# A change to a kernel

A Trainium2 kernel in Tile for eight cores. Each change is traced through the code before it is run; then its result is given, and at the end why.

## The inputs

From the reference program:

~~~python
kernel_name = 'mk_adj_seq_d1_adj_r2_ac45ef'
_drawn_inputs = setup_float32
def setup_float32(seed: int=0):
    np.random.seed(seed)
    _w = jnp.asarray
    def _rec_inputs():
        import jax
        import jax.numpy as jnp
        _gk = jax.random.key(0)
        x = -0.0005207 + 1.001 * jax.random.normal(jax.random.fold_in(_gk, 1), (8, 2048, 128), jnp.float32)
        _w = (1.0 + jnp.arange(2048, dtype=jnp.float32)) ** (-0.5)
        _w = _w / _w.mean()
        _pij = jnp.clip(0.000976562 * _w[:, None] * _w[None, :], 0.0, 1.0)
        _a = jax.random.uniform(jax.random.fold_in(_gk, 2), (8, 2048, 2048)) < _pij
        _a = jnp.logical_or(_a, jnp.eye(2048, dtype=bool))
        _af = _a.astype(jnp.float32)
        _af = _af * jax.random.uniform(jax.random.fold_in(_gk, 3), (8, 2048, 2048), jnp.float32, 0.05, 1)
        adj = _af
        return (x, adj)
    x, adj = _rec_inputs()
    def _L0_gnn_setup():
        import jax, jax.numpy as jnp
        import numpy as np
        ALPHA = 0.2
        key = jax.random.key(0)
        ks = jax.random.split(key, 6)
        B, N, F_IN, F_OUT = (4, 2048, 128, 128)
        return {'input': jax.random.normal(ks[0], (B, N, F_IN), dtype=jnp.float32), 'adj': jax.random.uniform(ks[1], (B, N, N), dtype=jnp.float32), 'W': jax.random.normal(ks[2], (F_IN, F_OUT), dtype=jnp.float32) * (np.sqrt(2.0) / np.sqrt(F_IN)), 'a1': jax.random.normal(ks[3], (F_OUT, 1), dtype=jnp.float32) * 0.1, 'a2': jax.random.normal(ks[4], (F_OUT, 1), dtype=jnp.float32) * 0.1, 'bias': jax.random.normal(ks[5], (N, F_OUT), dtype=jnp.float32) * 0.02}
    _L0_gnn_all = _L0_gnn_setup()
    _L0_gnn_in = {k: v for k, v in _L0_gnn_all.items() if k in ('W', 'a1', 'a2', 'bias')}
    del _L0_gnn_all
    return {'x': x, 'adj': adj, 'L0_gnn_W': _L0_gnn_in['W'], 'L0_gnn_a1': _L0_gnn_in['a1'], 'L0_gnn_a2': _L0_gnn_in['a2'], 'L0_gnn_bias': _L0_gnn_in['bias']}
def setup_float32(seed=0):
    import zlib
    import numpy as np
    out = dict(_drawn_inputs(seed))
    spreads = {}
    factors = {'L0_gnn_a1': 3.197, 'L0_gnn_a2': 2.793, 'L0_gnn_bias': 2.837}
    for name, (base, spread) in spreads.items():
        noise = np.random.default_rng([zlib.crc32(name.encode()), seed]).standard_normal(out[name].shape)
        drawn = base * np.exp(spread * noise) if base else spread * noise
        out[name] = jnp.asarray(drawn.astype(out[name].dtype))
    for name, factor in factors.items():
        out[name] = (out[name] * factor).astype(out[name].dtype)
    return out
def setup_inputs():
    return {k: jnp.asarray(v).astype(jnp.bfloat16) for k, v in setup_float32(0).items()}
~~~

## The kernel

This version passes the check below.

~~~python
from contextlib import ExitStack
from concourse import mybir, bass
from concourse.masks import make_identity
from concourse.replica_groups import get_cc_xor_peer_info
B, N, F = 8, 2048, 128
P = 128
NT = N // P
NC, CW = 4, 512
BF = mybir.dt.bfloat16
FH = mybir.dt.float16
F32 = mybir.dt.float32
ACT = mybir.ActivationFunctionType
ALU = mybir.AluOpType
AX = mybir.AxisListType
ET = mybir.EngineType
KIND = "RRTRTTRTTTTTTTTT"
ADD = "BBDPMPMMPMDPPPDP"
XHAT = "AADDADDDDADDDDDD"
ORDER = ("u0 u1 u3 t0 f0 p0 p1 u7 u2 h0 u4 s0 d2 s1 u5 z0 u6 p2 u8 p3 z1 r0 t6 u9 r2 x0 p4 x1 u11 p5 u14 p6 r4 x2 u12 "
         "p7 x3 u10 r6 x4 p8 x5 p9 d10 x6 r8 p10 u13 r9 x7 p11 x8 x9 p12 u15 d14 r11 p13 x10 p14 x11 r13 x12 x13 p15 r14 x14 z15 r15 x15")
POOL = "a3 a3 m7 m4 a5 a5 m6 m9 a8 a11 a8 a12 a12 a11 a13 a13 a15 a15"
GATE = [-1, -1, -1, 0, 1, 2, 3, 4, 4, 6, 6, 6, 6, 8]
PRE_AFTER, BIAS_BEFORE = 10, 14
UBUFS, HALVED = 8, 3
Z_MAX = 1e25
def input_shard_spec():
    return {
        "x": (("core_a", "core_b", "hbm"), None, None),
        "adj": (("core_a", "core_b", "hbm"), None, None),
    }
def safe_y(tc, nc, epool, wpool, spool, adj_v, xT, hj, wsp, f2, ident, wz, y, scratch, base_rows):
    H = N // 2
    f1 = [epool.tile([P, H], F32, name=f"f1f{h}", tag="u") for h in range(2)]
    for c in range(4):
        for h in range(2):
            nc.tensor.matmul(y[c][:], lhsT=wsp[:, 0, h:h + 1].to_broadcast([P, P]), rhs=xT[:, 512 * c:512 * c + 512],
                             start=(h == 0), stop=(h == 1))
        nc.vector.tensor_copy(out=f1[c // 2][:, 512 * (c % 2):512 * (c % 2) + 512], in_=y[c][:])
    for c in range(4):
        base_rows(c)
    rows = epool.tile([P, NT, P], BF, name="rows", tag="u")
    e = [epool.tile([P, H], F32, name=f"ef{h}", tag="u") for h in range(2)]
    Pt = wpool.tile([P, N], BF, name="Pf", tag="Pt", bufs=5)
    m = spool.tile([P, 4], F32, name="m")
    z = spool.tile([P, 4], F32, name="zf")
    g = spool.tile([P, 1], F32, name="gf")
    xs = spool.tile([P, F], BF, name="xsf")
    xh = spool.tile([P, F], BF, name="xf", bufs=1)
    with tc.For_i(0, NT, 1) as i:
        nc.scalar.dma_start(out=rows[:], in_=adj_v[:, :, bass.ds(i * P, P)])
        nc.vector.tensor_copy(out=g[:], in_=f2[:, bass.ds(i, 1)])
        nc.vector.tensor_copy(out=xs[:], in_=hj[:, bass.ds(i * F, F)])
        for h in range(2):
            nc.vector.tensor_scalar(out=e[h][:], in0=f1[h][:], scalar1=g[:], scalar2=None, op0=ALU.add)
            nc.vector.scalar_tensor_tensor(out=e[h][:], in0=e[h][:], scalar=0.2, in1=e[h][:], op0=ALU.mult, op1=ALU.max)
            a = scratch[:].bitcast(BF)
            for t in range(8):
                nc.tensor.transpose(a[:, t * P:(t + 1) * P], rows[:, 8 * h + t, :], ident[:])
            nc.vector.tensor_tensor(out=e[h][:], in0=a, in1=e[h][:], op=ALU.mult)
            nc.vector.tensor_reduce(out=m[:, h:h + 1], in_=e[h][:], axis=AX.X, op=ALU.max)
        nc.vector.tensor_tensor(out=m[:, 2:3], in0=m[:, 0:1], in1=m[:, 1:2], op=ALU.max)
        nc.vector.tensor_scalar(out=m[:, 3:4], in0=m[:, 2:3], scalar1=-1.0, scalar2=None, op0=ALU.mult)
        for h in range(2):
            nc.scalar.activation(out=Pt[:, H * h:H * h + H], in_=e[h][:], func=ACT.Exp, bias=m[:, 3:4], accum_out=z[:, h:h + 1])
        nc.vector.tensor_tensor(out=z[:, 2:3], in0=z[:, 0:1], in1=z[:, 1:2], op=ALU.add)
        nc.vector.reciprocal(out=z[:, 3:4], in_=z[:, 2:3])
        nc.vector.tensor_scalar(out=xh[:], in0=xs[:], scalar1=z[:, 3:4], scalar2=None, op0=ALU.mult)
        for c in range(4):
            for k in range(4):
                nc.tensor.matmul(y[c][:, k * P:(k + 1) * P], lhsT=Pt[:, 512 * c + k:512 * c + 512:4], rhs=xh[:],
                                 start=False, stop=False, skip_group_check=True)
    for c in range(4):
        nc.tensor.matmul(y[c][:], lhsT=wz[:, 0:P], rhs=wz[:], start=False, stop=True, skip_group_check=True)
def kernel(tc, ins, outs):
    nc = tc.nc
    x, adj = ins["x"], ins["adj"]
    W, a1, a2, bias = ins["L0_gnn_W"], ins["L0_gnn_a1"], ins["L0_gnn_a2"], ins["L0_gnn_bias"]
    out = outs[0]
    with ExitStack() as stack:
        cpool = stack.enter_context(tc.sbuf_pool(name="const", bufs=1))
        epool = stack.enter_context(tc.sbuf_pool(name="ework", bufs=UBUFS))
        wpool = stack.enter_context(tc.sbuf_pool(name="work", bufs=3))
        spool = stack.enter_context(tc.sbuf_pool(name="small", bufs=4))
        yps = stack.enter_context(tc.psum_pool(name="yps", bufs=1))
        psum = ExitStack()
        aps = psum.enter_context(tc.psum_pool(name="aps", bufs=2))
        xT = cpool.tile([P, N], BF, name="xT")
        hj = cpool.tile([P, NT, F], BF, name="hj")
        Wsb = cpool.tile([P, F], BF, name="Wsb")
        a12 = cpool.tile([P, 2], BF, name="a12")
        bi = cpool.tile([P, NT, F], BF, name="bi")
        adj_v = adj[0].rearrange("(t p) j -> p t j", p=P)
        loads, col = [], {}
        for k in range(NT):
            last = next((l for l in reversed(loads) if l[0] == "R"), None)
            if KIND[k] == "R" and last is not None and len(last[1]) == 1:
                last[1].append(k)
                continue
            loads.append((KIND[k], [k], sum(1 if l[0] == "T" else 2 for l in loads)))
        adj_sb = {}
        for i, (kind, tiles, c0) in enumerate(loads):
            tl = cpool.tile([P, N * len(tiles)], BF, name=f"adj{i}")
            for h, k in enumerate(tiles):
                adj_sb[k], col[k] = tl, c0 + h
        def load(i):
            kind, tiles, c0 = loads[i]
            src = adj[0][:, P * c0:P * (c0 + len(tiles))]
            dst = adj_sb[tiles[0]]
            if kind == "T":
                return nc.sync.dma_start_transpose(out=dst[:], in_=src)
            return nc.sync.dma_start(out=dst[:].rearrange("p (t w) -> p t w", t=NT), in_=src.rearrange("(t p) j -> p t j", p=P))
        nc.sync.dma_start(out=Wsb[:], in_=W[:, :])
        nc.sync.dma_start_transpose(out=xT[:], in_=x[0])
        nc.scalar.dma_start(out=a12[:, 0:1], in_=a1[:, :])
        nc.gpsimd.dma_start(out=a12[:, 1:2], in_=a2[:, :])
        ident = cpool.tile([P, P], BF, name="ident")
        make_identity(nc, ident[:])
        f08 = cpool.tile([P, N], FH, name="f08")
        f02 = cpool.tile([P, N], FH, name="f02")
        f12 = cpool.tile([P, NT, 3], F32, name="f12")
        f2 = f12[:, :, 1]
        f2n = f12[:, :, 2]
        wz = cpool.tile([P, 512], BF, name="wz")
        identh = cpool.tile([P, P], FH, name="identh")
        f1s = cpool.tile([P, NT], F32, name="f1s")
        dg = cpool.tile([P, NT, P], BF, name="dg")
        zr = cpool.tile([P, 2 * NT, 2], F32, name="zr")
        zs = cpool.tile([P, 1], F32, name="zs")
        wact = cpool.tile([P, 1], F32, name="wact")
        wa = cpool.tile([P, 3], F32, name="wa")
        WT = cpool.tile([P, F], BF, name="WT")
        wsp = cpool.tile([P, 3, 2], BF, name="wsp")
        ones = cpool.tile([P, 1], F32, name="ones")
        flg = cpool.tile([1, 1], mybir.dt.int32, name="flg")
        every = cpool.tile([P, B, NT * F], BF, name="every")
        sync_on = lambda d, m: tc.add_manual_dep(
            d.ins, m.ins.name, mybir.DependencyInfo(mybir.DependencyClass.Sync, mybir.DependencyReason.DATA), reason="pace the loads")
        with tc.manual_schedule(engines={ET.PE, ET.DVE, ET.Activation, ET.Pool, ET.SP}):
            for i in range(len(loads)):
                if GATE[i] < 0:
                    load(i)
            nc.vector.memset(wz[:], 0.0)
            nc.vector.tensor_copy(out=identh[:], in_=ident[:])
            nc.scalar.activation(out=wact[:], in_=wz[:, 0:1], func=ACT.Exp)
            warm = aps.tile([P, 512], F32, name="warm", tag="aT")
            def warm_mm(n, w=512):
                for _ in range(n):
                    nc.tensor.matmul(warm[:, 0:w], lhsT=wz[:, 0:P], rhs=wz[:, 0:w], start=True, stop=True)
            warm_mm(4)
            wt_ps = yps.tile([P, F], BF, name="wt_ps", tag="y0")
            nc.tensor.transpose(wt_ps[:], Wsb[:], ident[:])
            warm_mm(2)
            nc.vector.tensor_copy(out=WT[:], in_=wt_ps[:])
            wa_ps = yps.tile([P, 2], F32, name="wa_ps", tag="y1")
            nc.tensor.matmul(wa_ps[:], lhsT=WT[:], rhs=a12[:], start=True, stop=True)
            warm_mm(3)
            nc.vector.tensor_copy(out=wa[:, 0:2], in_=wa_ps[:])
            nc.vector.tensor_scalar(out=wa[:, 2:3], in0=wa_ps[:, 1:2], scalar1=-0.8, scalar2=None, op0=ALU.mult)
            nc.vector.tensor_copy(out=wsp[:, :, 0], in_=wa[:])
            nc.vector.tensor_tensor(out=wsp[:, :, 1], in0=wa[:], in1=wsp[:, :, 0], op=ALU.subtract)
            f2_ps = aps.tile([P, NT, 3, 2], F32, name="f2_ps", tag="aT")
            f1_ps = [yps.tile([P, 512], F32, name=f"f1_{c}", tag=f"y{(c + 2) % 4}") for c in range(4)]
            for c in range(4):
                for h in range(2):
                    nc.tensor.matmul(f1_ps[c][:], lhsT=wsp[:, 0, h:h + 1].to_broadcast([P, P]), rhs=xT[:, 512 * c:512 * c + 512],
                                     start=(h == 0), stop=(h == 1))
                if c == 1:
                    for jt in range(NT):
                        nc.tensor.matmul(f2_ps[:, jt], lhsT=xT[:, P * jt:P * jt + P], rhs=wsp[:], start=True, stop=True)
            def evac(eng, dst, c, scale):
                if eng is nc.vector:
                    eng.tensor_scalar(out=dst[:, 512 * c:512 * c + 512], in0=f1_ps[c][:], scalar1=scale, scalar2=None, op0=ALU.mult)
                else:
                    eng.activation(out=dst[:, 512 * c:512 * c + 512], in_=f1_ps[c][:], func=ACT.Copy, scale=scale)
            evac(nc.vector, f08, 0, 0.8)
            for c in range(1, 4):
                evac(nc.scalar, f08, c, 0.8)
            nc.vector.tensor_reduce(out=f12[:], in_=f2_ps[:], axis=AX.X, op=ALU.add)
            if "B" in ADD:
                nc.gpsimd.tensor_scalar(out=f1s[:], in0=f12[:, :, 0], scalar1=0.2, scalar2=None, op0=ALU.mult)
                for h in range(2):
                    nc.gpsimd.tensor_tensor(out=dg[:, 8 * h:8 * h + 8, :], in0=ident[:].unsqueeze(1).to_broadcast([P, 8, P]),
                                            in1=f1s[:, 8 * h:8 * h + 8].unsqueeze(2).to_broadcast([P, 8, P]), op=ALU.mult)
            nc.gpsimd.memset(ones[:], 1.0)
            us, ss, aTs, Pts, xhs, halves = {}, {}, {}, {}, {}, {}
            def st_u(jt, sl=slice(0, N)):
                c = col[jt]
                if jt not in us:
                    us[jt] = epool.tile([P, N], FH, name="u", tag="u")
                nc.vector.tensor_scalar(out=us[jt][:, sl], in0=f08[:, sl], scalar1=f2n[:, c:c + 1], scalar2=f2[:, c:c + 1],
                                        op0=ALU.max, op1=ALU.add)
            def st_a(jt):
                h = halves[jt] = halves.get(jt, -1) + 1
                sl = slice(1024 * h, 1024 * h + 1024)
                nc.gpsimd.tensor_tensor(out=us[jt][:, sl], in0=us[jt][:, sl], in1=f02[:, sl], op=ALU.add)
            def st_d(jt):
                nc.vector.tensor_tensor(out=us[jt][:], in0=us[jt][:], in1=f02[:], op=ALU.add)
            def st_dma(jt):
                nc.gpsimd.dma_start(out=us[jt][:], in_=f02[:], accum_op=ALU.add)
            def block(jt, t):
                _, tiles, c0 = next(l for l in loads if jt in l[1])
                o = P * (len(tiles) * t + col[jt] - c0)
                return adj_sb[jt][:, o:o + P]
            def st_t(jt):
                if KIND[jt] == "T":
                    aTs[jt] = adj_sb[jt][:]
                elif jt not in aTs:
                    aT = aps.tile([P, N], BF, name="aT", tag="aT")
                    for t in range(NT):
                        nc.tensor.transpose(aT[:, t * P:(t + 1) * P], block(jt, t), ident[:])
                    aTs[jt] = aT[:]
            def st_m(jt):
                s = ss[jt] = wpool.tile([P, N], FH, name="s")
                for sl in parts(jt):
                    m = nc.vector.tensor_tensor(out=s[:, sl], in0=aTs[jt][:, sl], in1=us[jt][:, sl], op=ALU.mult)
                for i, after in enumerate(GATE):
                    if after == jt:
                        sync_on(load(i), m)
                        if i == len(loads) - 1:
                            nc.sync.dma_start(out=bi[:].rearrange("p (c k) f -> p c (k f)", c=4),
                                              in_=bias[:, :].rearrange("(c p k) f -> p c (k f)", c=4, k=4))
            def st_e(jt):
                Pt = Pts[jt] = wpool.tile([P, N], BF, name="Pt", tag="Pt", bufs=5)
                for h, sl in enumerate(parts(jt)):
                    nc.scalar.activation(out=Pt[:, sl], in_=ss[jt][:, sl], func=ACT.Exp,
                                         accum_out=zr[:, NT + jt, 0:1] if jt < NT - 1 else zh[:, jt, h:h + 1])
            zh = cpool.tile([P, NT, 2], F32, name="zh")
            def parts(jt):
                return [slice(0, N)] if jt < NT - 1 else [slice(0, N // 2), slice(N // 2, N)]
            def st_s(jt):
                Pt = Pts[jt] = wpool.tile([P, N], BF, name="Pt", tag="Pt", bufs=5)
                for h in range(2):
                    ps = aps.tile([P, 1024], F32, name="sB", tag="aT")
                    for c in range(2):
                        o = 1024 * h + 512 * c
                        nc.tensor.matmul(ps[:, 512 * c:512 * c + 512], lhsT=identh[:], rhs=ss[jt][:, o:o + 512],
                                         start=True, stop=False, skip_group_check=True)
                        for t in range(4):
                            k = 8 * h + 4 * c + t
                            nc.tensor.matmul(ps[:, 512 * c + P * t:512 * c + P * t + P], lhsT=block(jt, k), rhs=dg[:, k, :],
                                             start=False, stop=(t == 3), skip_group_check=True)
                    nc.scalar.activation(out=Pt[:, 1024 * h:1024 * h + 1024], in_=ps[:], func=ACT.Exp, accum_out=zh[:, jt, h:h + 1])
            def st_z(jt):
                nc.vector.tensor_tensor(out=zr[:, NT + jt, 0:1], in0=zh[:, jt, 0:1], in1=zh[:, jt, 1:2], op=ALU.add)
            inv = set()
            def st_r(jt):
                lo = NT + jt - (1 if jt and jt - 1 not in inv else 0)
                nc.vector.reciprocal(out=zr[:, lo:NT + jt + 1, 1], in_=zr[:, lo:NT + jt + 1, 0])
                inv.update((lo - NT, jt))
            def st_x(jt):
                rz = zr[:, NT + jt, 1:2]
                xh = xhs[jt] = spool.tile([P, F], BF, name=f"xh{jt}", bufs=1)
                if XHAT[jt] == "D":
                    nc.vector.tensor_scalar(out=xh[:], in0=hj[:, col[jt], :], scalar1=rz, scalar2=None, op0=ALU.mult)
                else:
                    nc.scalar.activation(out=xh[:], in_=hj[:, col[jt], :], func=ACT.Copy, scale=rz)
            y = []
            def bias_rows(c, start):
                nc.tensor.matmul(y[c][:], lhsT=ident[:], rhs=bi[:, 4 * c:4 * c + 4, :], start=start, stop=False, skip_group_check=True)
            def x_rows(c):
                for k in range(4):
                    nc.tensor.matmul(y[c][:, k * P:(k + 1) * P], lhsT=xT[:, 512 * c + k:512 * c + 512:4], rhs=ident[:],
                                     start=False, stop=False, skip_group_check=True)
            def base_rows(c):
                bias_rows(c, True)
                x_rows(c)
            def st_y(jt):
                for c in range(4):
                    for k in range(4):
                        nc.tensor.matmul(y[c][:, k * P:(k + 1) * P], lhsT=Pts[jt][:, 512 * c + k:512 * c + 512:4], rhs=xhs[jt][:],
                                         start=False, stop=(jt == NT - 1), skip_group_check=True)
            def st_flag():
                for k in range(5):
                    if k == 0:
                        nc.gpsimd.tensor_scalar(out=zr[:, 0:NT, :], in0=f12[:, :, 0:2], scalar1=0.205, scalar2=None, op0=ALU.mult)
                    else:
                        nc.gpsimd.tensor_tensor(out=zr[:, 0:NT, :], in0=zr[:, 0:NT, :], in1=zr[:, 0:NT, :], op=ALU.mult)
            def st_h():
                for c in range(4):
                    h_ps = yps.tile([P, 512], F32, name="h_ps", tag=f"y{(c + 2) % 4}")
                    for k in range(4):
                        o = 512 * c + P * k
                        nc.tensor.matmul(h_ps[:, P * k:P * k + P], lhsT=xT[:, o:o + P], rhs=Wsb[:], start=True, stop=True)
                    nc.scalar.copy(out=hj[:, 4 * c:4 * c + 4, :], in_=h_ps[:])
            if "R" in KIND:
                st_t(KIND.index("R"))
            pool_order = POOL.split()
            cc = None
            toks = ORDER.split()
            have_f02 = False
            first = [int(t[1:]) for t in toks if t[0] == "u"][:HALVED]
            for sl in (slice(0, N // 2), slice(N // 2, N)):
                for k in first:
                    st_u(k, sl)
            for tok in [t for t in toks if t[0] != "u" or int(t[1:]) not in first]:
                op, k = tok[0], int(tok[1:])
                if op == "z" and k == NT - 1:
                    break
                if op == "u":
                    st_u(k)
                elif op == "s":
                    st_s(k)
                elif op == "d":
                    st_d(k)
                elif op == "t":
                    st_t(k)
                elif op == "p":
                    st_t(k)
                    st_m(k)
                    if ADD[k] != "B":
                        st_e(k)
                elif op == "f":
                    nc.scalar.activation(out=f02[:], in_=f08[:], func=ACT.Copy, scale=0.25)
                    have_f02 = True
                elif op == "g":
                    nc.vector.tensor_scalar(out=f02[:], in0=f08[:], scalar1=0.25, scalar2=None, op0=ALU.mult)
                    have_f02 = True
                elif op == "h":
                    st_h()
                elif op == "z":
                    st_z(k)
                elif op == "r":
                    st_r(k)
                else:
                    if k == 0:
                        y += [yps.tile([P, 512], F32, name=f"y{c}", tag=f"y{c}") for c in range(4)]
                        for c in range(4):
                            nc.tensor.matmul(y[c][:], lhsT=wz[:, 0:P], rhs=wz[:], start=True, stop=False, skip_group_check=True)
                    st_x(k)
                    if k == BIAS_BEFORE:
                        for c in range(4):
                            bias_rows(c, False)
                    st_y(k)
                if tok == f"p{PRE_AFTER}":
                    for c in range(4):
                        x_rows(c)
                while have_f02 and pool_order and int(pool_order[0][1:]) in us:
                    pt = pool_order.pop(0)
                    (st_a if pt[0] == "a" else st_dma)(int(pt[1:]))
                if cc is None and not pool_order and tok == "p15":
                    st_flag()
                    cc = stack.enter_context(tc.collective(replica_groups=[list(range(8))], shared_outs=[every[:]], sems=14))
            def take_y(c):
                dst = every[:, 0, 512 * c:512 * c + 512]
                if c % 2 == 0:
                    nc.scalar.copy(out=dst, in_=y[c][:])
                else:
                    nc.vector.tensor_copy(out=dst, in_=y[c][:])
            nc.vector.tensor_reduce(out=zs[:], in_=zr[:, 0:2 * NT - 1, :].rearrange("p t a -> p (t a)"), axis=AX.X, op=ALU.add)
            scratch = aps.tile([P, 512], F32, name="scratch", tag="aT")
            fl = scratch[0:1, 0:1]
            nc.tensor.matmul(fl, lhsT=ones[:], rhs=zs[:], start=True, stop=False)
            st_z(NT - 1)
            st_r(NT - 1)
            st_x(NT - 1)
            for h in range(2):
                nc.tensor.matmul(fl, lhsT=ones[:], rhs=zr[:, 2 * NT - 1, h:h + 1], start=False, stop=(h == 1))
            nc.vector.tensor_scalar(out=flg[:], in0=fl, scalar1=Z_MAX, scalar2=None, op0=ALU.is_le)
            st_y(NT - 1)
            take_y(0)
            take_y(1)
            safe = nc.values_load(flg[0:1, 0:1], engines=[ET.PE, ET.DVE, ET.Activation, ET.SP, ET.Pool], min_val=0, max_val=1)
            with tc.If(safe < 1):
                safe_y(tc, nc, epool, wpool, spool, adj_v, xT, hj[:].rearrange("p t f -> p (t f)"), wsp, f2, ident, wz, y, scratch,
                       base_rows)
                take_y(0)
                take_y(1)
            take_y(2)
            take_y(3)
            psum.close()
        out_v = out.rearrange("b (c p k) f -> p c b (k f)", c=4, k=4)
        pieces = [((1,), 0, 2), ((1,), 2, 4)] + [((r, r + 1), c, c + 1) for r, c in (
            (4, 0), (2, 0), (4, 1), (4, 2), (6, 0), (2, 1), (4, 3), (2, 2), (6, 1), (2, 3), (6, 2), (6, 3))]
        for arm in tc.SwitchCoreId([ET.Pool, ET.SP], n=128):
            rank = arm.logical % 8
            info = {r: get_cc_xor_peer_info(arm.logical - rank + r, r) for r in range(1, 8)}
            if rank:
                to = info[rank]
                for c in range(NC):
                    sl = slice(CW * c, CW * c + CW)
                    sem = next(cc.sems[i] for i, (who, lo, hi) in enumerate(pieces) if rank in who and lo <= c < hi)
                    cc.remote_dma(every[:, rank, sl], every[:, 0, sl], remote_sem=sem,
                                  pid=to.peer_pid, routing_id=to.peer_routing_id, dma_engine_mask=to.peer_dma_mask)
            else:
                cc.wait_entry_barrier(synchronizes=[])
                def write(who, lo, hi):
                    if hi - lo == 1:
                        nc.sync.dma_start(out=out_v[:, lo, who[0]:who[-1] + 1, :],
                                          in_=every[:, who[0]:who[-1] + 1, CW * lo:CW * hi])
                    else:
                        nc.sync.dma_start(out=out_v[:, lo:hi, who[0], :],
                                          in_=every[:, who[0], CW * lo:CW * hi].rearrange("p (c w) -> p c w", c=hi - lo))
                write((0,), 0, 1)
                write((0,), 1, 2)
                write((0,), 2, 3)
                for i, (who, lo, hi) in enumerate(pieces):
                    n = (hi - lo) * sum(bin(info[r].peer_dma_mask).count("1") for r in who)
                    cc.wait_inc(cc.sems[i], n, acquire=[every[:, who[0]:who[-1] + 1, CW * lo:CW * hi]])
                    write(who, lo, hi)
                    if i == 0:
                        write((0,), 3, 4)
~~~

## The check

Each version is built for the chip and then run in the instruction-level simulator with its race detector on. The run must end, and the outputs must be finite and agree with the reference within bounds. A version can fail by a data race, a semaphore race, a deadlock, NaN or inf, wrong values, a read of memory that it has not written, or a refusal by the build. The simulator fills memory that was never written with NaN and refuses most reads of bytes that still belong to an earlier tile. Tile gives a tile its slot at its first write; tiles of one tag take their slots in the order in which the code first writes them, while other ready work may be reordered; a deadlock over slots is found when the kernel is built.

## Change 1, to the kernel above

~~~diff
--- before.py
+++ after.py
@@ -14,12 +14,12 @@
 AX = mybir.AxisListType
 ET = mybir.EngineType
 KIND = "RRTRTTRTTTTTTTTT"
-ADD = "BBDPMPMMPMDPPPDP"
-XHAT = "AADDADDDDADDDDDD"
-ORDER = ("u0 u1 u3 t0 f0 p0 p1 u7 u2 h0 u4 s0 d2 s1 u5 z0 u6 p2 u8 p3 z1 r0 t6 u9 r2 x0 p4 x1 u11 p5 u14 p6 r4 x2 u12 "
-         "p7 x3 u10 r6 x4 p8 x5 p9 d10 x6 r8 p10 u13 r9 x7 p11 x8 x9 p12 u15 d14 r11 p13 x10 p14 x11 r13 x12 x13 p15 r14 x14 z15 r15 x15")
-POOL = "a3 a3 m7 m4 a5 a5 m6 m9 a8 a11 a8 a12 a12 a11 a13 a13 a15 a15"
-GATE = [-1, -1, -1, 0, 1, 2, 3, 4, 4, 6, 6, 6, 6, 8]
+ADD = "BDPMMMBPMPPPDPDP"
+XHAT = "AADADDDDDDDDDDDD"
+ORDER = ("u2 u0 t0 u1 f0 p0 h0 s0 d1 u3 u5 u4 u11 p1 u7 p2 u9 r1 p3 z0 u8 r0 t6 x0 x1 p4 u6 p5 p6 r3 r4 u15 s6 x2 u10 x3 "
+         "p7 u12 z6 p8 x4 r6 p9 r7 u13 x5 x6 p10 d12 p11 x7 r9 u14 x8 x9 r10 p12 x10 p13 r11 d14 x11 p14 r13 x12 x13 p15 r14 x14 z15 r15 x15")
+POOL = "a2 m3 m5 a2 m4 a11 a7 m8 a9 a7 a9 a10 a10 a11 a13 a13 a15 a15"
+GATE = [-1, -1, -1, 0, 2, 2, 3, 5, 6, 6, 8, 8, 11, 12]
 PRE_AFTER, BIAS_BEFORE = 10, 14
 UBUFS, HALVED = 8, 3
 Z_MAX = 1e25
~~~

### Trace

1. The diff, in order.
   - `ADD`: `B` at 0 and 6 (was 0 and 1). Touches `dg`, tag `aT`, `zh`, `zr`.
   - `XHAT`: `A` at 0, 1, 3.
   - `ORDER`: new queue order. Touches tags `u`, `s`, `Pt`, `aT`, `y0`–`y3`, and `zr`.
   - `POOL`: new order of adds into `us`.
   - `GATE`: new pacing of the 14 loads.

2. Loads. `KIND` is unchanged and gives [0,1], [2], [3,6], [4], [5], [7], … [15], which is 14 entries matching 14 gates. Gates 0,2,2,3,5,6,6,8,8,11,12 release tiles 4,5,7,8,9,10,11,12,13,14,15. Each gate precedes its tile: tile 4 follows m0, tile 9 follows m5, tile 15 follows m12. `bi` goes out at p12, and `bias_rows` runs at x14. Closed.

3. Is tile 6 legal as `B`? `block(6,t)` needs the row layout. KIND[6] is `R`, c0=3 and col=4, so o = 128*(2t+1), ending at 128*32 = 4096, the tile's width. `"B" in ADD` still builds `dg`. Closed.

4. Pool adds. After `f0`: a2. After u3: m3. After u5: m5, a2. After u4: m4. After u11: a11. After u7: a7, before p2. After u8: m8, a9, a7, a9. After u10: a10, a10, a11. After u13: a13, a13, a15, a15. Tiles 1, 12, 14 have `d` tokens before their `p`; 0 and 6 are `B`. Each add precedes its multiply, and the list is empty by p15, so the collective opens.

5. Slots of `u`, eight of them. First writes run 2,0,1,3,5,4,11,7, then 9. By u9, p0, p1 and p2 have released three slots. Around u13 the live tiles are 11,15,10,12,13. Would a strict rotation make u13 wait on tile 11, multiplied later on the same engine? The former order put u14 ahead of p7 in the same position under a rotation, and it builds, so the allocation is from free slots. No cycle.

6. Slots of `Pt`, five. At s6 the live set is 2,3,4,5,6; x2 and x3 follow before p7. At p8 it is 4–8, then x4; at p9 it is 5–9; at p11 it is 7–11. It never exceeds five. Tag `s`: at most the current one plus tile 0 or 6. Tag `aT`, after `warm` and `f2_ps`: tile 0, two `sB`, tile 1, 3, 6, two `sB`, `scratch`; from the first `sB` on, each release is an earlier DVE or ACT instruction. Tags `y`: `h0` precedes x0. Closed.

7. Denominators. Who writes `zr[:, 16+jt, 0]`? For a non-`B` tile, `st_e` through `accum_out=zr[:, NT + jt, 0:1]`. For a `B` tile, only `st_z`. So slot 16 (tile 0) is written at token `z0`, and slot 22 at `z6`.

8. Does every reciprocal follow its writers? The line is `lo = NT + jt - (1 if jt and jt - 1 not in inv else 0)`. At `r1`, `inv` is empty, so lo = 16+1-1 = 16 and the read is `zr[:, 16:18, 0]`. The printed order is `p2 u9 r1 p3 z0 u8 r0`. Slot 17 was written by e1; slot 16 is written only by `z0`, two tokens later on the same engine.

9. Could another write have filled slot 16? `st_flag` writes `zr[:, 0:NT, :]`, slots 0–15, after p15. `accum_out` for tile 0 is never emitted to `zr`, since `if ADD[k] != "B"` skips `st_e(0)` and `st_s(0)` writes `zh`. `zr` has no memset, and `const` has one buffer. The bytes are never written, hence NaN in the simulator. The block is `manual_schedule` over DVE, so `r1` stays ahead of `z0`.

10. Does the damage last? `r0` later has jt=0, lo=16, and rewrites `zr[:,16,1]` after `z0`, before x0 and before the `zs` sum. The final values are right, but the reciprocal has still consumed unwritten bytes and produced NaN on the way.

11. The other pairs: r3 covers 2,3; r4 covers 4; r6 covers 5,6 after z6; r7; r9 covers 8,9; r10; r11; r13 covers 12,13; r14. Each input is written by then, and every tile is inverted before its `x`.

12. Weighing: one fault, on every schedule. `r1` reads `zr[:,16,0]` before its sole writer. The forecast is a refusal for a read of never-written memory; a NaN report from the same instruction is the near alternative, and survival is possible only if the transient is overlooked.

Verdict before the run: it reads memory that it has not written, or goes out of bounds (chance of passing: 10 in 100).

### Result

The version read memory that it had not written, or went out of bounds.

~~~text
concourse.bass_interp.WorkerFailure: Worker process crashed during simulation: 1 (exit code 1), 2 (exit code 1), 3 (exit code 1), 4 (exit code 1), 5 (exit code 1), 6 (exit code 1), 7 (exit code 1), 8 (exit code 1)
Worker 1 raised RuntimeError: Attempt to read data for sbuf tensor zr_147 (id: 33) accessed memory that's partially uninitialized
(The other workers' errors are in this exception's `raised`, and on stderr.)
~~~

## Trying a fix

Step 8 found it: `zr_147` in the message is the tile `zr`, and its partially uninitialized read is `r1` taking slots 16 and 17 before `z0` writes slot 16. Moving `z0` ahead of `r1` supplies the missing write; the other `r` tokens already follow their writers.

~~~diff
--- before.py
+++ after.py
@@ -17,5 +17,5 @@
 ADD = "BDPMMMBPMPPPDPDP"
 XHAT = "AADADDDDDDDDDDDD"
-ORDER = ("u2 u0 t0 u1 f0 p0 h0 s0 d1 u3 u5 u4 u11 p1 u7 p2 u9 r1 p3 z0 u8 r0 t6 x0 x1 p4 u6 p5 p6 r3 r4 u15 s6 x2 u10 x3 "
+ORDER = ("u2 u0 t0 u1 f0 p0 h0 s0 d1 u3 u5 u4 u11 p1 u7 p2 u9 z0 r1 p3 u8 r0 t6 x0 x1 p4 u6 p5 p6 r3 r4 u15 s6 x2 u10 x3 "
          "p7 u12 z6 p8 x4 r6 p9 r7 u13 x5 x6 p10 d12 p11 x7 r9 u14 x8 x9 r10 p12 x10 p13 r11 d14 x11 p14 r13 x12 x13 p15 r14 x14 z15 r15 x15")
 POOL = "a2 m3 m5 a2 m4 a11 a7 m8 a9 a7 a9 a10 a10 a11 a13 a13 a15 a15"
~~~

`z0` reads both `zh` sums of tile 0, which `s0` emits well before, and neither needs later DVE work, so no cycle arises. `r1` then inverts written slots 16 and 17, and `r0` repeats one harmlessly. Slot counts for `u`, `Pt`, `s` and `aT` stay unchanged. The remaining risk is a race elsewhere in the new order that the early stop hid. Chance of passing: 88 in 100.

The patched version passed the check.

The pass confirms that with `z0` ahead of `r1` no unwritten slot of `zr` is read, and the check reported no second fault behind the early stop; the patched version was not run on a chip. It cures the fault and keeps the rest of the new order. It gives up no overlap: `r1` already waits for tile 1's exponential, which the Activation queue takes after those of `s0`. The pairing in `lo` could be mended instead.

## Why change 1 failed

The rule that decides the case comes from the check: a DVE instruction's read of SBUF bytes never written is refused, even where a later write would replace the result.

The earlier kernel had the same `lo` line. There its `ORDER` protected it: `r0` followed `z0`, and the next reciprocal was `r2`, after `z1`.

By the code a chip's results would not suffer: the stray value goes to `zr[:, 16, 1]`, which `r0` rewrites before `x0` and the `zs` sum read it. Not run on a chip.

The trace in hindsight. The forecast was right, and by the real cause. Steps 7 to 9 decided it, and the patched version, which only moves `z0`, passed.

Step 10 goes too far with "produced NaN on the way": the message shows the read itself refused, so in this run the reciprocal produced nothing. The rest of that step, that `r0` rewrites the slot before `x0`, agrees with the code.

Step 5 inferred from the former order, which builds, that `u` slots come from a free pool. The failing version already built, since its simulation started, and the patched version ran to the end, so the slots counted in steps 5 and 6 hold up.

Step 7 is too general about tiles that are not `B`: for tile 15 `st_e` writes `zh[:, jt, h:h + 1]`, and slot 31 is written by `st_z(NT - 1)` after the token loop. `st_r(NT - 1)` follows that, so the verdict is not touched.

The trace named no second fault, and the run of the patched version showed none.

To carry over. When a change reorders tokens in a schedule whose helper also handles the preceding index if that index is not yet done, evaluate the helper's range at each token and check that every slot in it has been written by then, especially a slot whose sum is written by a separate, later token.
